# A change to a kernel

A Trainium2 kernel in raw Bass. Each change is traced through the code before it is run; then its result is given, and at the end why.

## The inputs

From the reference program:

~~~python
kernel_name = 'mk_seq_preln_d1_jaxref_r8_e4fd31'
_drawn_inputs = setup_inputs
def setup_inputs(seed: int=0):
    np.random.seed(seed)
    _w = jnp.asarray
    def _L0_attn_setup():
        import jax, jax.numpy as jnp
        import numpy as np
        HIDDEN = 256
        NUM_HEADS = 16
        HEAD_DIM = 128
        WINDOW = 128
        ROPE_THETA = 10000.0
        B, L = (1, 512)
        def _apply_rotary(x, cos, sin):
            d2 = x.shape[-1] // 2
            x1, x2 = (x[..., :d2], x[..., d2:])
            return jnp.concatenate([x1 * cos - x2 * sin, x2 * cos + x1 * sin], axis=-1)
        key = jax.random.key(seed)
        k0, k1, k2, k3, k4 = jax.random.split(key, 5)
        s = 1.0 / np.sqrt(HIDDEN)
        return {'hidden_states': jax.random.normal(k0, (B, L, HIDDEN), dtype=jnp.float32), 'wq': jax.random.normal(k1, (HIDDEN, NUM_HEADS * HEAD_DIM), dtype=jnp.float32) * s, 'wk': jax.random.normal(k2, (HIDDEN, NUM_HEADS * HEAD_DIM), dtype=jnp.float32) * s, 'wv': jax.random.normal(k3, (HIDDEN, NUM_HEADS * HEAD_DIM), dtype=jnp.float32) * s, 'wo': jax.random.normal(k4, (NUM_HEADS * HEAD_DIM, HIDDEN), dtype=jnp.float32) * s}
    _L0_attn_in = _L0_attn_setup()
    def _L0_ffn_setup():
        import jax, jax.numpy as jnp
        import numpy as np
        EPS = 1e-08
        def _bit_quant(w):
            scale = jnp.maximum(jnp.mean(jnp.abs(w)), EPS)
            w_ternary = jnp.clip(jnp.round(w / scale), -1.0, 1.0)
            return w + jax.lax.stop_gradient(w_ternary - w)
        key = jax.random.key(seed)
        k = jax.random.split(key, 5)
        emb, dff = (256, 1024)
        B, S = (4, 256)
        x = jax.random.normal(k[0], (B, S, emb), dtype=jnp.float32)
        w1 = jax.random.normal(k[1], (dff, emb), dtype=jnp.float32) * 0.02
        b1 = jax.random.normal(k[2], (dff,), dtype=jnp.float32) * 0.02
        w2 = jax.random.normal(k[3], (emb, dff), dtype=jnp.float32) * 0.02
        b2 = jax.random.normal(k[4], (emb,), dtype=jnp.float32) * 0.02
        return {'x': x, 'w1': w1, 'b1': b1, 'w2': w2, 'b2': b2}
    _L0_ffn_in = _L0_ffn_setup()
    _d = {'L0_attn_hidden_states': _L0_attn_in['hidden_states'], 'L0_attn_wq': _L0_attn_in['wq'], 'L0_attn_wk': _L0_attn_in['wk'], 'L0_attn_wv': _L0_attn_in['wv'], 'L0_attn_wo': _L0_attn_in['wo'], 'L0_ffn_w1': _L0_ffn_in['w1'], 'L0_ffn_b1': _L0_ffn_in['b1'], 'L0_ffn_w2': _L0_ffn_in['w2'], 'L0_ffn_b2': _L0_ffn_in['b2']}
    _x0 = _d['L0_attn_hidden_states']
    _d['L0_attn_hidden_states'] = jax.random.normal(jax.random.fold_in(jax.random.key(seed), 1), (1, 1024, 256), dtype=_x0.dtype)
    del _x0
    return _d
def setup_inputs(seed=0):
    import zlib
    import numpy as np
    out = dict(_drawn_inputs(seed))
    spreads = {}
    factors = {'L0_ffn_b1': 42.62, 'L0_ffn_b2': 64.0}
    for name, (base, spread) in spreads.items():
        noise = np.random.default_rng([zlib.crc32(name.encode()), seed]).standard_normal(out[name].shape)
        drawn = base * np.exp(spread * noise) if base else spread * noise
        out[name] = jnp.asarray(drawn.astype(out[name].dtype))
    for name, factor in factors.items():
        out[name] = (out[name] * factor).astype(out[name].dtype)
    return out
~~~

## The kernel

This version passes the check below. Parts that the changes do not touch are left out, as marked.

~~~python
from contextlib import ExitStack
import concourse.bass as bass
from concourse import mybir
P = 128
ALU = mybir.AluOpType
ACT = mybir.ActivationFunctionType
AX = mybir.AxisListType
F32 = mybir.dt.float32
F32R = mybir.dt.float32r
BIG = 3.4028234663852886e38
def preln_block_kernel(nc, x, wq, wk, wv, wo, w1t, b1, w2t, b2, cos_t, sin_t, in_prev, mask_t, ident, out):
    T, D = x.shape
    HD = P
    HEADS = wq.shape[1] // HD
    PAIRS = HEADS // 2
    NT = T // P
    KD = D // P
    F = w1t.shape[1]
    NF = F // P
    HALF = T // 2
    SCALE = float(HD) ** -0.5
    EPS_LN = 1e-5
    EPS_Q = 1e-8
    NW = D * F
    CHUNKS = 4 * HEADS
    LAST = 8 * PAIRS - 1
    assert T == 1024 and D == 256 and F == 1024
    with ExitStack() as ctx:
        def sb(name, shape, dt=F32):
            return ctx.enter_context(nc.sbuf_tensor(name, shape, dt))
        def bank(name):
            return ctx.enter_context(nc.psum_tensor(name, [P, 512], F32))
        def sem(name):
            return ctx.enter_context(nc.semaphore(name))
# ... lines 35 to 47 left out
        turn = [sb(f"turn{c}", [P, 512]) for c in range(4)]
        swapped = [sb(f"swapped{c}", [P, 512]) for c in range(4)]
        cos_sb = sb("cos_sb", [P, T])
        sin_sb = sb("sin_sb", [P, T])
        in_prev_sb = sb("in_prev_sb", [P, P], mybir.dt.int32)
        mask_sb = sb("mask_sb", [P, 2, P])
        nothing = sb("nothing", [P, P])
# ... lines 55 to 72 left out
        w1_raw = sb("w1_raw", [P, KD * F])
        w2_raw = sb("w2_raw", [P, NF * D])
        w1_sb = sb("w1_sb", [P, KD, F], F32R)
        w2_sb = sb("w2_sb", [P, NF, D], F32R)
# ... lines 77 to 83 left out
        mean_ones = sb("mean_ones", [P, P])
        abs_sum = sb("abs_sum", [P, 2, 4])
        mean_abs = sb("mean_abs", [P, 2])
        thr = sb("thr", [P, 2, 2])
        gelu_tmp = turn
        final = xnorm
        PR = [bank(f"PR{i}") for i in range(2)]
        SC = [bank(f"SC{i}") for i in range(2)]
        PT = bank("PT")
        OT = bank("OT")
        VO = [bank(f"VO{i}") for i in range(2)]
        x_in = [sem(f"x_in{i}") for i in range(4)]
        tab_in = sem("tab_in")
        mask_in = sem("mask_in")
        ident_in = sem("ident_in")
        bias_in = sem("bias_in")
        w12_in = [sem(f"w{k + 1}_in") for k in range(2)]
# ... lines 101 to 123 left out
        sin_done = sem("sin_done")
        rot_done = sem("rot_done")
# ... lines 126 to 140 left out
        v_copied = sem("v_copied")
        wo_done = sem("wo_done")
        wo_added = sem("wo_added")
        abs_done = sem("abs_done")
        mean_done = sem("mean_done")
        mean_read = sem("mean_read")
        thr_done = sem("thr_done")
        below_done = sem("below_done")
        above_done = sem("above_done")
        tern_done = sem("tern_done")
        h_done = sem("h_done")
        gelu_done = sem("gelu_done")
        ghi_done = sem("ghi_done")
# ... lines 154 to 157 left out
        out_done = sem("out_done")
        def half_of(c):
            return slice((c // 2) * HALF, (c // 2 + 1) * HALF)
        def before(s, d=1):
            return ((s - d) % 8) // 4, (s - d) % 4
# ... lines 163 to 166 left out
        def _(sp):
            xv = x.rearrange("(t p) d -> p t d", p=P)
            ov = out.rearrange("(t p) d -> p t d", p=P)
            def load_head(head, a):
                for w, src in ((0, wq), (1, wk)):
                    s = src.rearrange("(k p) n -> p k n", p=P)
                    sp.dma_start(qk_raw[a][:, w], s[:, :, bass.ds(head * HD, HD)]).then_inc(qk_in[a], 16)
            def load_v(pair):
                s = wv.rearrange("(k p) n -> p k n", p=P)
                sp.dma_start(v_raw[:], s[:, :, bass.ds(pair * 2 * HD, 2 * HD)]).then_inc(v_in, 16)
            def load_o(pair):
                s = wo[bass.ds(pair * 2 * HD, 2 * HD), :].rearrange("(a p) n -> p a n", p=P)
                sp.dma_start(o_raw[:], s).then_inc(o_in, 16)
            def swap(m, c):
                sp.wait_ge(proj_copied, m + 1)
                for to, fr in ((0, HD // 2), (HD // 2, 0)):
                    sp.dma_start(swapped[c][to:to + HD // 2, :],
                                 turn[c][fr:fr + HD // 2, :]).then_inc(swap_in[c], 16)
            def pair_steps(pair, ahead):
                for s in range(8):
                    if not (ahead == 0 and s >= 4):
                        swap(8 * pair + s + 4, s % 4)
                    if s == 2 and ahead == 2:
                        sp.wait_ge(qklo_done, 2 * pair + 3)
                        load_head(2 * pair + 4, 0)
                    if s == 6 and ahead == 2:
                        sp.wait_ge(qklo_done, 2 * pair + 4)
                        load_head(2 * pair + 5, 1)
                    if s == 4 and ahead == 2:
                        sp.wait_ge(vlo_done, pair + 2)
                        load_v(pair + 2)
                    if s == 7 and ahead >= 1:
                        sp.wait_ge(olo_done, pair + 1)
                        load_o(pair + 1)
            for i in range(4):
                sp.dma_start(xres[:, 2 * i:2 * i + 2], xv[:, 2 * i:2 * i + 2]).then_inc(x_in[i], 16)
                if i == 0:
                    sp.dma_start(ident_sb[:], ident).then_inc(ident_in, 16)
                if i == 1:
                    load_head(0, 0)
            load_v(0)
            sp.dma_start(cos_sb[:], cos_t).then_inc(tab_in, 16)
            sp.dma_start(sin_sb[:], sin_t).then_inc(tab_in, 16)
            load_head(1, 1)
            sp.dma_start(in_prev_sb[:], in_prev).then_inc(mask_in, 16)
            sp.dma_start(mask_sb[:].rearrange("p b q -> p (b q)"), mask_t).then_inc(mask_in, 16)
            sp.wait_ge(qklo_done, 1)
            load_head(2, 0)
            swap(0, 0)
            swap(1, 1)
            sp.wait_ge(vlo_done, 1)
            load_v(1)
            load_o(0)
            swap(2, 2)
            swap(3, 3)
            sp.wait_ge(qklo_done, 2)
            load_head(3, 1)
            sp.dma_start(w1_raw[:].rearrange("p (k f) -> p k f", k=KD),
                         w1t.rearrange("(k p) f -> p k f", p=P)).then_inc(w12_in[0], 16)
            sp.dma_start(w2_raw[:].rearrange("p (f n) -> p f n", f=NF),
                         w2t.rearrange("(f p) n -> p f n", p=P)).then_inc(w12_in[1], 16)
            sp.dma_start(b1_sb[:], b1).then_inc(bias_in, 16)
            sp.dma_start(b2_sb[:], b2.rearrange("(a d) -> a d", a=1).broadcast_to([P, D])).then_inc(bias_in, 16)
            pair_steps(0, 2)
            with sp.Fori(1, PAIRS - 2) as pair:
                pair_steps(pair, 2)
            pair_steps(PAIRS - 2, 1)
            pair_steps(PAIRS - 1, 0)
            for c in range(NT // 2):
                sp.wait_ge(fin_done, c + 1)
                sp.dma_start(ov[:, 2 * c:2 * c + 2], final[:, 2 * c:2 * c + 2]).then_inc(out_done, 16)
            sp.wait_ge(out_done, 16 * (NT // 2))
        @block.tensor
        def _(pe):
            mm = nc.tensor.matmul
            def transpose_x(ln, half):
                banks = (SC, PR)[ln]
                for kd in range(KD):
                    if half == 1:
                        pe.wait_ge(xt_lo_done, ln * 4 + kd + 1)
                    if kd == 0:
                        pe.wait_ge(xn_ready, ln * NT + half * 4 + 4)
                    for t in range(4):
                        last = nc.tensor.transpose(banks[kd][:, t * P:(t + 1) * P],
                                                   xnorm[:, half * 4 + t, kd * P:(kd + 1) * P], ident_sb[:])
                    last.then_inc(xt_ready, 1)
            def project(head, a, c, m):
                if c == 0:
                    pe.wait_ge(qklo_done, head + 1)
                if not (isinstance(m, int) and m < 2):
                    pe.wait_ge(proj_copied, m - 1)
                n = 0
                for kd in range(KD):
                    for wt, xt in ((qk_lo[a], xT_hi), (qk_hi[a], xT_lo), (qk_hi[a], xT_hi)):
                        last = mm(PR[c % 2][:], wt[:, c % 2, kd], xt[:, kd, half_of(c)],
                                  start=(n == 0), stop=(n == 3 * KD - 1))
                        n += 1
                last.then_inc(proj_done, 1)
            def project_v(pair, c, v):
                if c == 0:
                    pe.wait_ge(vlo_done, pair + 1)
                if c >= 2:
                    pe.wait_ge(v_copied, v - 1)
                elif not (isinstance(v, int) and v < 8):
                    pe.wait_ge(wo_added, v - 5)
                if isinstance(v, int) and v == 4:
                    pe.wait_ge(mean_read, 2)
                for i in range(2):
                    t = 2 * c + i
                    n = 0
# ... lines 277 to 298 left out
            def transpose_probs(n, j):
                pe.wait_ge(scaled, n + 1)
                if not (isinstance(n, int) and n == 0):
                    pe.wait_ge(pt_masked, n)
                for i in range(2):
                    last = nc.tensor.transpose(PT[:, i * P:(i + 1) * P], probs[j % 2][:, i], ident_sb[:])
                last.then_inc(pt_done, 1)
            def weigh_v(n, pair, a, j):
                pe.wait_ge(pt_masked, n + 1)
                pe.wait_ge(v_copied, 4 * pair + j + 1)
                if not (isinstance(n, int) and n == 0):
                    pe.wait_ge(otlo_done, n)
                for i in range(2):
                    t = 2 * j + i
                    b0 = 1 if t == 0 else 0
                    for b in range(b0, 2):
                        last = mm(OT[:, i * P:(i + 1) * P], v_sb[:, t - 1 + b, a * HD:(a + 1) * HD],
                                  probsT[:, i, b], start=(b == b0), stop=(b == 1))
                last.then_inc(pv_done, 1)
            def project_out(pair, c, w, last_pair=False):
                if c == 0:
                    pe.wait_ge(olo_done, pair + 1)
                pe.wait_ge(otlo_done, 8 * pair + 5 + c)
                if c >= 2 or last_pair:
                    pe.wait_ge(wo_added, w - 1)
                else:
                    pe.wait_ge(v_copied, w + 7)
                for i in range(2):
                    t = 2 * c + i
# ... lines 328 to 332 left out
                            n += 1
                last.then_inc(wo_done, 1)
            def means_of_abs():
                pe.wait_ge(abs_done, 2)
                pe.wait_ge(v_copied, 3)
                mm(VO[0][:, 0:8], mean_ones[:], abs_sum[:].rearrange("p k i -> p (k i)"),
                   start=True, stop=True).then_inc(mean_done, 1)
            def pair_steps(pair, first, last):
                for s in range(8):
                    n = 8 * pair + s
                    a, j = s // 4, s % 4
                    pa, pj = before(s)
                    if not (first and s == 0):
                        transpose_probs(n - 1, pj)
                    scores(n, 2 * pair + a, a, j)
                    if 1 <= s <= 4 and not first:
                        project_out(pair - 1, s - 1, 4 * pair - 5 + s)
                    if s == 0:
                        project_v(pair, 3, 4 * pair + 3)
                    if s >= 5 and not last:
                        project_v(pair + 1, s - 5, 4 * pair + s - 1)
                    if not (last and s >= 4):
                        project(2 * pair + a + 1, 1 - a, j, n + 4)
                    if not (first and s == 0):
                        weigh_v(n - 1, pair if s > 0 else pair - 1, pa, pj)
                    if s == 4 and first:
                        means_of_abs()
                    if s == 7 and last:
                        project_out(pair, 0, 4 * pair, True)
            pe.wait_ge(ident_in, 16)
            transpose_x(0, 0)
            pe.wait_ge(xt_lo_done, 2)
# ... lines 365 to 367 left out
            project_v(0, 0, 0)
            project_v(0, 1, 1)
            pe.wait_ge(xt_lo_done, 4)
            project_v(0, 2, 2)
            project(0, 0, 2, 2)
            project(0, 0, 3, 3)
            pair_steps(0, True, False)
            with pe.Fori(1, PAIRS - 1) as pair:
                pair_steps(pair, False, False)
            pair_steps(PAIRS - 1, False, True)
            transpose_probs(LAST, 3)
            project_out(PAIRS - 1, 1, 4 * PAIRS - 3, True)
            weigh_v(LAST, PAIRS - 1, 1, 3)
            project_out(PAIRS - 1, 2, 4 * PAIRS - 2)
            transpose_x(1, 0)
            project_out(PAIRS - 1, 3, 4 * PAIRS - 1)
            hb = [SC[0], SC[1], VO[0], VO[1]]
            pe.wait_ge(tern_done, 2)
            for half in range(2):
                pe.wait_ge(xt_lo_done, 4 + 2 * half + 2)
                for f in range(NF):
                    k = half * NF + f
                    if k >= 4:
                        pe.wait_ge(gelu_done, k - 3)
                    for kd in range(KD):
                        for p_, xt in enumerate((xT_lo, xT_hi)):
                            last = mm(hb[k % 4][:], w1_sb[:, kd, f * P:(f + 1) * P],
                                      xt[:, kd, half * HALF:(half + 1) * HALF],
                                      start=(kd == 0 and p_ == 0), stop=(kd == KD - 1 and p_ == 1))
                    last.then_inc(h_done, 1)
                    if k == 1:
                        transpose_x(1, 1)
            yb = [OT, PT, PR[0], PR[1]]
            for c in range(NT // 2):
                pe.wait_ge(glo_done[0], (c // 2 + 1) * (NF - NF // 4))
                pe.wait_ge(glo_done[1], (c // 2 + 1) * (NF // 4))
                for i in range(2):
                    t = 2 * c + i
# ... lines 406 to 411 left out
        def _(act):
            copy = nc.scalar.copy
            def xt_hi(ln, half):
                banks = (SC, PR)[ln]
                for kd in range(KD):
                    act.wait_ge(xt_ready, ln * 4 + half * 2 + kd + 1)
                    copy(xT_hi[:, kd, half * HALF:(half + 1) * HALF], banks[kd][:]).then_inc(xt_hi_done, 1)
            def qkhi(a, loads, head, reused):
                act.wait_ge(qk_in[a], 32 * loads)
                if reused:
                    act.wait_ge(proj_done, 4 * (head - 1))
                copy(qk_hi[a][:], qk_raw[a][:]).then_inc(qkhi_done, 1)
            def vhi(pair, reused):
                act.wait_ge(v_in, 16 * (pair + 1))
                if reused:
                    act.wait_ge(v_done, 4 * pair)
                copy(v_hi[:], v_raw[:]).then_inc(vhi_done, 1)
# ... lines 429 to 433 left out
            def copy_proj(c, m):
                act.wait_ge(proj_done, m + 1)
                if not (isinstance(m, int) and m < 4):
                    act.wait_ge(rotlo_done, m - 3)
                copy(turn[c][:], PR[c % 2][:]).then_inc(proj_copied, 1)
            def rothi(a, c, m):
                act.wait_ge(rot_done, m + 1)
                copy(rot_hi(a, c % 2)[:, half_of(c)], turn[c][:]).then_inc(rothi_done, 1)
# ... lines 442 to 453 left out
            def copy_v(c, v):
                act.wait_ge(v_done, v + 1)
                copy(v_sb[:, 2 * c:2 * c + 2], VO[c % 2][:].rearrange("p (t n) -> p t n", t=2)).then_inc(v_copied, 1)
            def ot_hi(n, a, j):
                act.wait_ge(pv_done, n + 1)
                copy(oT_hi(a)[:, 2 * j * P:(2 * j + 2) * P], OT[:, 0:256]).then_inc(othi_done, 1)
            def abs_sums(k):
                act.wait_ge(w12_in[k], 16)
                raw = (w1_raw, w2_raw)[k]
                dest = (w1_sb, w2_sb)[k][:].rearrange("p a b -> p (a b)")
                for i in range(4):
                    cs = slice(i * NW // P // 4, (i + 1) * NW // P // 4)
                    last = nc.scalar.activation(dest[:, cs], raw[:, cs], ACT.Abs, accum_out=abs_sum[:, k, i:i + 1])
                last.then_inc(abs_done, 1)
            def pair_steps(pair, first, last):
                for s in range(8):
                    n = 8 * pair + s
# ... lines 471 to 492 left out
                        vhi(pair + 1, True)
                    if s == (4 if last else 6):
                        ohi(pair, not first)
                    if s in (2, 3) and first:
                        abs_sums(s - 2)
            nc.scalar.preload_act_table(ACT.Exp)
            qkhi(0, 1, 0, False)
            xt_hi(0, 0)
            vhi(0, False)
            copy_proj(0, 0)
            copy_proj(1, 1)
            xt_hi(0, 1)
            qkhi(1, 1, 1, False)
            copy_v(0, 0)
            copy_v(1, 1)
            copy_v(2, 2)
            copy_proj(2, 2)
            rothi(0, 0, 0)
            copy_proj(3, 3)
            rothi(0, 1, 1)
            pair_steps(0, True, False)
            with act.Fori(1, PAIRS - 1) as pair:
                pair_steps(pair, False, False)
            pair_steps(PAIRS - 1, False, True)
            xt_hi(1, 0)
            ot_hi(LAST, 1, 3)
            nc.scalar.preload_act_table(ACT.Gelu)
            act.wait_ge(bias_in, 32)
            hb = [SC[0], SC[1], VO[0], VO[1]]
            for k in range(2 * NF):
                f = k % NF
                act.wait_ge(h_done, k + 1)
                if k >= 4:
                    act.wait_ge(glo_done[1 if k % 4 == 3 else 0], glo_count(k - 4))
                nc.scalar.activation(gelu_tmp[k % 4][:], hb[k % 4][:], ACT.Gelu,
                                     bias=b1_sb[:, f:f + 1]).then_inc(gelu_done, 1)
                if k == 2:
                    xt_hi(1, 1)
        @block.vector
        def _(dve):
            tt = nc.vector.tensor_tensor
            def norm_stats(ln, half):
                hs = slice(half * 4, half * 4 + 4)
                for t in range(half * 4, half * 4 + 4):
                    if ln == 0 and t % 2 == 0:
                        dve.wait_ge(x_in[t // 2], 16)
                    if ln == 1 and t % 2 == 0:
                        dve.wait_ge(wo_added, 4 * PAIRS - 3 + t // 2)
                    nc.vector.bn_stats(stats[:, t], xres[:, t]).then_inc(bn_done, 1)
                for t in range(half * 4, half * 4 + 4):
                    dve.wait_ge(bn_done, ln * NT + t + 1)
                    nc.vector.bn_aggr(mv[:, t], stats[:, t]).then_inc(aggr_done, 1)
                dve.wait_ge(aggr_done, ln * NT + half * 4 + 4)
                nc.vector.tensor_scalar(var_eps[:, hs], mv[:, hs, 1], EPS_LN, None, ALU.add).then_inc(var_ready, 1)
            def normalise(ln, half):
                dve.wait_ge(rstd_ready, 2 * ln + half + 1)
                for t in range(half * 4, half * 4 + 4):
                    nc.vector.tensor_scalar(xnorm[:, t], xres[:, t], mv[:, t, 0:1], rstd[:, t:t + 1],
                                            ALU.subtract, ALU.mult).then_inc(xn_ready, 1)
            def xt_lo(ln, half):
                banks = (SC, PR)[ln]
                hs = slice(half * HALF, (half + 1) * HALF)
                for kd in range(KD):
                    dve.wait_ge(xt_hi_done, ln * 4 + half * 2 + kd + 1)
                    tt(xT_lo[:, kd, hs], banks[kd][:], xT_hi[:, kd, hs].bitcast(F32),
                       ALU.subtract).then_inc(xt_lo_done, 1)
            def times_cos(c, m, swaps):
                dve.wait_ge(swap_in[c], 32 * swaps)
                tt(turn[c][:], turn[c][:], cos_sb[:, half_of(c)], ALU.mult).then_inc(cos_done, 1)
            def rotlo(a, c, m):
                dve.wait_ge(rothi_done, m + 1)
                tt(rot_lo(a, c % 2)[:, half_of(c)], turn[c][:], rot_hi(a, c % 2)[:, half_of(c)].bitcast(F32),
                   ALU.subtract).then_inc(rotlo_done, 1)
            def merge(n, j, first_in_loop):
                if first_in_loop:
                    dve.wait_ge(scores_done, n + 1)
                    nc.vector.memset(rowsum[:, j % 2], 0.0)
                else:
                    dve.wait_ge(mask_in, 32)
                    dve.wait_ge(scores_done, n + 1)
                sc = SC[j % 2][:].rearrange("p (i b k) -> p i b k", i=2, b=2)
# ... lines 574 to 587 left out
            def mask_pt(n):
                dve.wait_ge(pt_done, n + 1)
                if not (isinstance(n, int) and n == 0):
                    dve.wait_ge(pv_done, n)
                tt(probsT[:], PT[:, 0:256].rearrange("p (i q) -> p i q", i=2).unsqueeze(2).broadcast_to([P, 2, 2, P]),
                   mask_sb[:].unsqueeze(1).broadcast_to([P, 2, 2, P]), ALU.mult).then_inc(pt_masked, 1)
            def ot_lo(n, a, j):
                dve.wait_ge(othi_done, n + 1)
                ts = slice(2 * j * P, (2 * j + 2) * P)
                tt(oT_lo(a)[:, ts], OT[:, 0:256], oT_hi(a)[:, ts].bitcast(F32), ALU.subtract).then_inc(otlo_done, 1)
            def add_out(c, w):
                dve.wait_ge(wo_done, w + 1)
                ts = slice(2 * c, 2 * c + 2)
                tt(xres[:, ts], VO[c % 2][:].rearrange("p (t d) -> p t d", t=2), xres[:, ts], ALU.add).then_inc(wo_added, 1)
            def thresholds():
                dve.wait_ge(mean_done, 1)
                for k in range(2):
                    nc.vector.tensor_reduce(mean_abs[:, k:k + 1], VO[0][:, 4 * k:4 * k + 4], AX.X,
                                            ALU.add).then_inc(mean_read, 1)
                dve.wait_ge(mean_read, 2)
                nc.vector.tensor_scalar(thr[:, :, 0], mean_abs[:], EPS_Q, 0.5, ALU.max, ALU.mult)
                nc.vector.tensor_scalar(thr[:, :, 1], mean_abs[:], EPS_Q, -0.5, ALU.max, ALU.mult).then_inc(thr_done, 1)
            def pair_steps(pair, first, last):
                for s in range(8):
                    n = 8 * pair + s
                    m = n + 4
                    j = s % 4
                    if not (first and s == 0):
                        mask_pt(n - 1)
                    merge(n, j, s < 2 and not isinstance(n, int))
                    if not (last and s >= 6):
                        rotlo(*before(s + 4, 2), m - 2)
                    inverse_sum(n, j)
                    if not (last and s >= 5):
                        c1 = (s - 1) % 4
                        times_cos(c1, m - 1, 2 * pair + (s + 3) // 4 + 1)
                    if not (first and s == 0):
                        ot_lo(n - 1, *before(s))
                    if 1 <= s <= 4 and not first:
                        add_out(s - 1, 4 * pair - 5 + s)
                    if s == 4 and first:
                        thresholds()
                    if s == 7 and last:
                        add_out(0, 4 * pair)
            nc.vector.memset(mean_ones[:], 1.0 / NW)
            nc.vector.memset(minus_half[:], -0.5).then_inc(consts_set, 1)
            norm_stats(0, 0)
            normalise(0, 0)
            norm_stats(0, 1)
            xt_lo(0, 0)
            normalise(0, 1)
            xt_lo(0, 1)
            dve.wait_ge(tab_in, 32)
            times_cos(0, 0, 1)
            times_cos(1, 1, 1)
            rotlo(0, 0, 0)
            times_cos(2, 2, 1)
            rotlo(0, 1, 1)
            dve.wait_ge(nothing_set, 1)
            dve.wait_ge(mask_in, 32)
            pair_steps(0, True, False)
            with dve.Fori(1, PAIRS - 1) as pair:
                pair_steps(pair, False, False)
            pair_steps(PAIRS - 1, False, True)
            mask_pt(LAST)
            add_out(1, 4 * PAIRS - 3)
            norm_stats(1, 0)
            normalise(1, 0)
            ot_lo(LAST, 1, 3)
            add_out(2, 4 * PAIRS - 2)
            xt_lo(1, 0)
            add_out(3, 4 * PAIRS - 1)
            norm_stats(1, 1)
            normalise(1, 1)
            def ghi(k):
                hs = slice((k // NF) * HALF, (k // NF + 1) * HALF)
                dve.wait_ge(gelu_done, k + 1)
                nc.vector.tensor_copy(gT_hi[:, k % NF, hs], gelu_tmp[k % 4][:]).then_inc(ghi_done, 1)
            def glo(k):
                hs = slice((k // NF) * HALF, (k // NF + 1) * HALF)
                dve.wait_ge(ghi_done, k + 1)
                tt(gT_lo[:, k % NF, hs], gelu_tmp[k % 4][:], gT_hi[:, k % NF, hs].bitcast(F32),
                   ALU.subtract).then_inc(glo_done[0], 1)
            ghi(0)
            for k in range(2 * NF):
                if k + 1 < 2 * NF:
                    ghi(k + 1)
                if k % 4 != 3:
                    glo(k)
                if k == 1:
                    xt_lo(1, 1)
            yb = [OT, PT, PR[0], PR[1]]
            dve.wait_ge(b2_added, NT)
            for c in range(NT // 2):
                dve.wait_ge(y_done, c + 1)
                tt(final[:, 2 * c:2 * c + 2], yb[c][:].rearrange("p (t d) -> p t d", t=2), xres[:, 2 * c:2 * c + 2],
                   ALU.add).then_inc(fin_done, 1)
        @block.gpsimd
        def _(pool):
            tt = nc.gpsimd.tensor_tensor
            def rsqrt(ln, half):
                hs = slice(half * 4, half * 4 + 4)
                pool.wait_ge(var_ready, 2 * ln + half + 1)
                tt(rstd[:, hs], var_eps[:, hs], minus_half[:, hs], ALU.pow).then_inc(rstd_ready, 1)
            def qklo(a, head):
                pool.wait_ge(qkhi_done, head + 1)
                tt(qk_lo[a][:], qk_raw[a][:], qk_hi[a][:].bitcast(F32), ALU.subtract).then_inc(qklo_done, 1)
            def vlo(pair):
                pool.wait_ge(vhi_done, pair + 1)
                tt(v_lo[:], v_raw[:], v_hi[:].bitcast(F32), ALU.subtract).then_inc(vlo_done, 1)
            def olo(pair):
                pool.wait_ge(ohi_done, pair + 1)
                tt(o_lo[:], o_raw[:], o_hi[:].bitcast(F32), ALU.subtract).then_inc(olo_done, 1)
            def rotate(c, m, swaps):
                pool.wait_ge(swap_in[c], 32 * swaps)
                tt(swapped[c][:], swapped[c][:], sin_sb[:, half_of(c)], ALU.mult).then_inc(sin_done, 1)
                pool.wait_ge(cos_done, m + 1)
                pool.wait_ge(sin_done, m + 1)
                tt(turn[c][:], turn[c][:], swapped[c][:], ALU.add).then_inc(rot_done, 1)
            def ternary(part):
                k, part = part // 3, part % 3
                raw = (w1_raw, w2_raw)[k]
                dest = (w1_sb, w2_sb)[k][:].rearrange("p a b -> p (a b)")
                if part == 0:
                    pool.wait_ge(thr_done, 1)
                    nc.gpsimd.tensor_scalar(dest, raw[:], thr[:, k, 1:2], None, ALU.is_lt).then_inc(below_done, 1)
                if part == 1:
                    nc.gpsimd.tensor_scalar(raw[:], raw[:], thr[:, k, 0:1], None, ALU.is_gt).then_inc(above_done, 1)
                if part == 2:
                    pool.wait_ge(below_done, k + 1)
                    pool.wait_ge(above_done, k + 1)
                    tt(dest, raw[:], dest.bitcast(F32), ALU.subtract).then_inc(tern_done, 1)
            def pair_steps(pair, first, last):
                for s in range(8):
                    m = 8 * pair + s + 4
# ... lines 723 to 729 left out
                        vlo(pair + 1)
                    if s == (4 if last else 6):
                        olo(pair)
                    if last and s < 6:
                        ternary(s)
            nc.gpsimd.memset(nothing[:], -BIG).then_inc(nothing_set, 1)
            qklo(0, 0)
            pool.wait_ge(consts_set, 1)
            rsqrt(0, 0)
            vlo(0)
            rsqrt(0, 1)
            pool.wait_ge(tab_in, 32)
            rotate(0, 0, 1)
            qklo(1, 1)
            rotate(1, 1, 1)
            rotate(2, 2, 1)
            pair_steps(0, True, False)
            with pool.Fori(1, PAIRS - 1) as pair:
                pair_steps(pair, False, False)
            pair_steps(PAIRS - 1, False, True)
            rsqrt(1, 0)
            rsqrt(1, 1)
            pool.wait_ge(bias_in, 32)
            for k in range(2 * NF):
                hs = slice((k // NF) * HALF, (k // NF + 1) * HALF)
                if k % 4 == 3:
                    pool.wait_ge(ghi_done, k + 1)
                    tt(gT_lo[:, k % NF, hs], gelu_tmp[k % 4][:], gT_hi[:, k % NF, hs].bitcast(F32),
                       ALU.subtract).then_inc(glo_done[1], 1)
                if k < NT:
                    pool.wait_ge(xn_ready, NT + k + 1)
# ... lines 761 to 772 left out
def kernel(L0_attn_hidden_states, L0_attn_wq, L0_attn_wk, L0_attn_wv, L0_attn_wo, L0_ffn_w1, L0_ffn_b1, L0_ffn_w2,
# ... lines 774 to 783 left out
    args = {k: nc.dram_tensor(f"in_{k}", v.shape, mybir.dt.from_np(v.dtype), kind="ExternalInput").ap()
            for k, v in arrays.items()}
    out = nc.dram_tensor("out_y", x[0].shape, F32, kind="ExternalOutput").ap()
# ... lines 787 to 790 left out
~~~

## The check

Each version is built for the chip and then run in the instruction-level simulator with its race detector on. The run must end, and the outputs must be finite and agree with the reference within bounds. A version can fail by a data race, a semaphore race, a deadlock, NaN or inf, wrong values, a read of memory that it has not written, or a refusal by the build. The simulator fills memory that was never written with NaN and refuses most reads of bytes that still belong to an earlier tile.

## Change 1, to the kernel above

~~~diff
--- before.py
+++ after.py
@@ -93,7 +93,7 @@
         OT = bank("OT")
         VO = [bank(f"VO{i}") for i in range(2)]
         x_in = [sem(f"x_in{i}") for i in range(4)]
-        tab_in = sem("tab_in")
+        tab_in = [sem(f"tab_in{i}") for i in range(2)]
         mask_in = sem("mask_in")
         ident_in = sem("ident_in")
         bias_in = sem("bias_in")
@@ -145,9 +145,9 @@
         mean_done = sem("mean_done")
         mean_read = sem("mean_read")
         thr_done = sem("thr_done")
-        below_done = sem("below_done")
-        above_done = sem("above_done")
-        tern_done = sem("tern_done")
+        below_done = [sem("w1_below"), sem("w2_below")]
+        above_done = sem("w2_above")
+        tern_done = [sem("w1_ternary"), sem("w2_ternary")]
         h_done = sem("h_done")
         gelu_done = sem("gelu_done")
         ghi_done = sem("ghi_done")
@@ -177,15 +177,24 @@
             def load_o(pair):
                 s = wo[bass.ds(pair * 2 * HD, 2 * HD), :].rearrange("(a p) n -> p a n", p=P)
                 sp.dma_start(o_raw[:], s).then_inc(o_in, 16)
+            def load_tables(half):
+                hs = slice(half * HALF, (half + 1) * HALF)
+                sp.dma_start(cos_sb[:, hs], cos_t[:, hs]).then_inc(tab_in[half], 16)
+                sp.dma_start(sin_sb[:, hs], sin_t[:, hs]).then_inc(tab_in[half], 16)
             def swap(m, c):
                 sp.wait_ge(proj_copied, m + 1)
                 for to, fr in ((0, HD // 2), (HD // 2, 0)):
                     sp.dma_start(swapped[c][to:to + HD // 2, :],
                                  turn[c][fr:fr + HD // 2, :]).then_inc(swap_in[c], 16)
-            def pair_steps(pair, ahead):
+            def pair_steps(pair, ahead, first=False):
                 for s in range(8):
                     if not (ahead == 0 and s >= 4):
                         swap(8 * pair + s + 4, s % 4)
+                    if first and s in (1, 2):
+                        h = NF // 2
+                        fs = slice((s - 1) * h, s * h)
+                        sp.dma_start(w2_raw[:].rearrange("p (f n) -> p f n", f=NF)[:, fs],
+                                     w2t.rearrange("(f p) n -> p f n", p=P)[:, fs]).then_inc(w12_in[1], 16)
                     if s == 2 and ahead == 2:
                         sp.wait_ge(qklo_done, 2 * pair + 3)
                         load_head(2 * pair + 4, 0)
@@ -205,15 +214,17 @@
                 if i == 1:
                     load_head(0, 0)
             load_v(0)
-            sp.dma_start(cos_sb[:], cos_t).then_inc(tab_in, 16)
-            sp.dma_start(sin_sb[:], sin_t).then_inc(tab_in, 16)
+            load_tables(0)
             load_head(1, 1)
             sp.dma_start(in_prev_sb[:], in_prev).then_inc(mask_in, 16)
             sp.dma_start(mask_sb[:].rearrange("p b q -> p (b q)"), mask_t).then_inc(mask_in, 16)
+            load_tables(1)
             sp.wait_ge(qklo_done, 1)
             load_head(2, 0)
             swap(0, 0)
             swap(1, 1)
+            sp.dma_start(w1_raw[:].rearrange("p (k f) -> p k f", k=KD),
+                         w1t.rearrange("(k p) f -> p k f", p=P)).then_inc(w12_in[0], 16)
             sp.wait_ge(vlo_done, 1)
             load_v(1)
             load_o(0)
@@ -221,13 +232,9 @@
             swap(3, 3)
             sp.wait_ge(qklo_done, 2)
             load_head(3, 1)
-            sp.dma_start(w1_raw[:].rearrange("p (k f) -> p k f", k=KD),
-                         w1t.rearrange("(k p) f -> p k f", p=P)).then_inc(w12_in[0], 16)
-            sp.dma_start(w2_raw[:].rearrange("p (f n) -> p f n", f=NF),
-                         w2t.rearrange("(f p) n -> p f n", p=P)).then_inc(w12_in[1], 16)
             sp.dma_start(b1_sb[:], b1).then_inc(bias_in, 16)
             sp.dma_start(b2_sb[:], b2.rearrange("(a d) -> a d", a=1).broadcast_to([P, D])).then_inc(bias_in, 16)
-            pair_steps(0, 2)
+            pair_steps(0, 2, True)
             with sp.Fori(1, PAIRS - 2) as pair:
                 pair_steps(pair, 2)
             pair_steps(PAIRS - 2, 1)
@@ -269,8 +276,6 @@
                     pe.wait_ge(v_copied, v - 1)
                 elif not (isinstance(v, int) and v < 8):
                     pe.wait_ge(wo_added, v - 5)
-                if isinstance(v, int) and v == 4:
-                    pe.wait_ge(mean_read, 2)
                 for i in range(2):
                     t = 2 * c + i
                     n = 0
@@ -321,6 +326,8 @@
                 pe.wait_ge(otlo_done, 8 * pair + 5 + c)
                 if c >= 2 or last_pair:
                     pe.wait_ge(wo_added, w - 1)
+                    if last_pair and c == 1:
+                        pe.wait_ge(mean_read, 2)
                 else:
                     pe.wait_ge(v_copied, w + 7)
                 for i in range(2):
@@ -333,9 +340,9 @@
                             n += 1
                 last.then_inc(wo_done, 1)
             def means_of_abs():
-                pe.wait_ge(abs_done, 2)
-                pe.wait_ge(v_copied, 3)
-                mm(VO[0][:, 0:8], mean_ones[:], abs_sum[:].rearrange("p k i -> p (k i)"),
+                pe.wait_ge(abs_done, 8)
+                pe.wait_ge(wo_added, 4 * PAIRS - 4)
+                mm(VO[1][:, 0:8], mean_ones[:], abs_sum[:].rearrange("p k i -> p (k i)"),
                    start=True, stop=True).then_inc(mean_done, 1)
             def pair_steps(pair, first, last):
                 for s in range(8):
@@ -344,21 +351,22 @@
                     pa, pj = before(s)
                     if not (first and s == 0):
                         transpose_probs(n - 1, pj)
-                    scores(n, 2 * pair + a, a, j)
+                    if not (last and s >= 4):
+                        project(2 * pair + a + 1, 1 - a, j, n + 4)
                     if 1 <= s <= 4 and not first:
                         project_out(pair - 1, s - 1, 4 * pair - 5 + s)
                     if s == 0:
                         project_v(pair, 3, 4 * pair + 3)
                     if s >= 5 and not last:
                         project_v(pair + 1, s - 5, 4 * pair + s - 1)
-                    if not (last and s >= 4):
-                        project(2 * pair + a + 1, 1 - a, j, n + 4)
+                    if not (last and s == 7):
+                        scores(n + 1, 2 * pair + (s + 1) // 4, (s + 1) // 4 % 2, (s + 1) % 4)
                     if not (first and s == 0):
                         weigh_v(n - 1, pair if s > 0 else pair - 1, pa, pj)
-                    if s == 4 and first:
+                    if s == 5 and last:
                         means_of_abs()
-                    if s == 7 and last:
-                        project_out(pair, 0, 4 * pair, True)
+                    if s >= 6 and last:
+                        project_out(pair, s - 6, 4 * pair + s - 6, True)
             pe.wait_ge(ident_in, 16)
             transpose_x(0, 0)
             pe.wait_ge(xt_lo_done, 2)
@@ -368,25 +376,26 @@
             project_v(0, 0, 0)
             project_v(0, 1, 1)
             pe.wait_ge(xt_lo_done, 4)
-            project_v(0, 2, 2)
             project(0, 0, 2, 2)
             project(0, 0, 3, 3)
+            project_v(0, 2, 2)
+            scores(0, 0, 0, 0)
             pair_steps(0, True, False)
             with pe.Fori(1, PAIRS - 1) as pair:
                 pair_steps(pair, False, False)
             pair_steps(PAIRS - 1, False, True)
             transpose_probs(LAST, 3)
-            project_out(PAIRS - 1, 1, 4 * PAIRS - 3, True)
+            project_out(PAIRS - 1, 2, 4 * PAIRS - 2, True)
             weigh_v(LAST, PAIRS - 1, 1, 3)
-            project_out(PAIRS - 1, 2, 4 * PAIRS - 2)
             transpose_x(1, 0)
             project_out(PAIRS - 1, 3, 4 * PAIRS - 1)
             hb = [SC[0], SC[1], VO[0], VO[1]]
-            pe.wait_ge(tern_done, 2)
             for half in range(2):
                 pe.wait_ge(xt_lo_done, 4 + 2 * half + 2)
                 for f in range(NF):
                     k = half * NF + f
+                    if k % 4 == 0 and half == 0:
+                        pe.wait_ge(tern_done[0], k // 4 + 1)
                     if k >= 4:
                         pe.wait_ge(gelu_done, k - 3)
                     for kd in range(KD):
@@ -395,9 +404,10 @@
                                       xt[:, kd, half * HALF:(half + 1) * HALF],
                                       start=(kd == 0 and p_ == 0), stop=(kd == KD - 1 and p_ == 1))
                     last.then_inc(h_done, 1)
-                    if k == 1:
+                    if k == 4:
                         transpose_x(1, 1)
             yb = [OT, PT, PR[0], PR[1]]
+            pe.wait_ge(tern_done[1], 1)
             for c in range(NT // 2):
                 pe.wait_ge(glo_done[0], (c // 2 + 1) * (NF - NF // 4))
                 pe.wait_ge(glo_done[1], (c // 2 + 1) * (NF // 4))
@@ -457,14 +467,13 @@
             def ot_hi(n, a, j):
                 act.wait_ge(pv_done, n + 1)
                 copy(oT_hi(a)[:, 2 * j * P:(2 * j + 2) * P], OT[:, 0:256]).then_inc(othi_done, 1)
-            def abs_sums(k):
-                act.wait_ge(w12_in[k], 16)
+            def abs_sums(k, i):
+                act.wait_ge(w12_in[k], 16 * (k + 1))
                 raw = (w1_raw, w2_raw)[k]
                 dest = (w1_sb, w2_sb)[k][:].rearrange("p a b -> p (a b)")
-                for i in range(4):
-                    cs = slice(i * NW // P // 4, (i + 1) * NW // P // 4)
-                    last = nc.scalar.activation(dest[:, cs], raw[:, cs], ACT.Abs, accum_out=abs_sum[:, k, i:i + 1])
-                last.then_inc(abs_done, 1)
+                cs = slice(i * NW // P // 4, (i + 1) * NW // P // 4)
+                nc.scalar.activation(dest[:, cs], raw[:, cs], ACT.Abs,
+                                     accum_out=abs_sum[:, k, i:i + 1]).then_inc(abs_done, 1)
             def pair_steps(pair, first, last):
                 for s in range(8):
                     n = 8 * pair + s
@@ -493,30 +502,30 @@
                         vhi(pair + 1, True)
                     if s == (4 if last else 6):
                         ohi(pair, not first)
-                    if s in (2, 3) and first:
-                        abs_sums(s - 2)
+                    if first:
+                        abs_sums(s // 4, s % 4)
             nc.scalar.preload_act_table(ACT.Exp)
             qkhi(0, 1, 0, False)
+            vhi(0, False)
             xt_hi(0, 0)
-            vhi(0, False)
+            qkhi(1, 1, 1, False)
             copy_proj(0, 0)
             copy_proj(1, 1)
             xt_hi(0, 1)
-            qkhi(1, 1, 1, False)
             copy_v(0, 0)
             copy_v(1, 1)
+            rothi(0, 0, 0)
+            copy_proj(2, 2)
+            rothi(0, 1, 1)
+            copy_proj(3, 3)
             copy_v(2, 2)
-            copy_proj(2, 2)
-            rothi(0, 0, 0)
-            copy_proj(3, 3)
-            rothi(0, 1, 1)
             pair_steps(0, True, False)
             with act.Fori(1, PAIRS - 1) as pair:
                 pair_steps(pair, False, False)
             pair_steps(PAIRS - 1, False, True)
+            nc.scalar.preload_act_table(ACT.Gelu)
+            ot_hi(LAST, 1, 3)
             xt_hi(1, 0)
-            ot_hi(LAST, 1, 3)
-            nc.scalar.preload_act_table(ACT.Gelu)
             act.wait_ge(bias_in, 32)
             hb = [SC[0], SC[1], VO[0], VO[1]]
             for k in range(2 * NF):
@@ -526,7 +535,7 @@
                     act.wait_ge(glo_done[1 if k % 4 == 3 else 0], glo_count(k - 4))
                 nc.scalar.activation(gelu_tmp[k % 4][:], hb[k % 4][:], ACT.Gelu,
                                      bias=b1_sb[:, f:f + 1]).then_inc(gelu_done, 1)
-                if k == 2:
+                if k == 4:
                     xt_hi(1, 1)
         @block.vector
         def _(dve):
@@ -559,6 +568,13 @@
             def times_cos(c, m, swaps):
                 dve.wait_ge(swap_in[c], 32 * swaps)
                 tt(turn[c][:], turn[c][:], cos_sb[:, half_of(c)], ALU.mult).then_inc(cos_done, 1)
+            def rotate(c):
+                if c == 0:
+                    dve.wait_ge(tab_in[0], 32)
+                times_cos(c, c, 1)
+                tt(swapped[c][:], swapped[c][:], sin_sb[:, half_of(c)], ALU.mult).then_inc(sin_done, 1)
+                dve.wait_ge(sin_done, c + 1)
+                tt(turn[c][:], turn[c][:], swapped[c][:], ALU.add).then_inc(rot_done, 1)
             def rotlo(a, c, m):
                 dve.wait_ge(rothi_done, m + 1)
                 tt(rot_lo(a, c % 2)[:, half_of(c)], turn[c][:], rot_hi(a, c % 2)[:, half_of(c)].bitcast(F32),
@@ -602,33 +618,45 @@
             def thresholds():
                 dve.wait_ge(mean_done, 1)
                 for k in range(2):
-                    nc.vector.tensor_reduce(mean_abs[:, k:k + 1], VO[0][:, 4 * k:4 * k + 4], AX.X,
+                    nc.vector.tensor_reduce(mean_abs[:, k:k + 1], VO[1][:, 4 * k:4 * k + 4], AX.X,
                                             ALU.add).then_inc(mean_read, 1)
                 dve.wait_ge(mean_read, 2)
                 nc.vector.tensor_scalar(thr[:, :, 0], mean_abs[:], EPS_Q, 0.5, ALU.max, ALU.mult)
                 nc.vector.tensor_scalar(thr[:, :, 1], mean_abs[:], EPS_Q, -0.5, ALU.max, ALU.mult).then_inc(thr_done, 1)
+            def ternary_w1(part):
+                if part == 0:
+                    dve.wait_ge(thr_done, 1)
+                fs = slice(part * F // 2, (part + 1) * F // 2)
+                raw = w1_raw[:].rearrange("p (k f) -> p k f", k=KD)[:, :, fs]
+                dest = w1_sb[:, :, fs]
+                nc.vector.tensor_scalar(dest, raw, thr[:, 0, 1:2], None, ALU.is_lt).then_inc(below_done[0], 1)
+                dve.wait_ge(below_done[0], part + 1)
+                nc.vector.scalar_tensor_tensor(dest, raw, thr[:, 0, 0:1], dest.bitcast(F32), ALU.is_gt,
+                                               ALU.subtract).then_inc(tern_done[0], 1)
             def pair_steps(pair, first, last):
                 for s in range(8):
                     n = 8 * pair + s
                     m = n + 4
                     j = s % 4
+                    merge(n, j, s < 2 and not isinstance(n, int))
                     if not (first and s == 0):
                         mask_pt(n - 1)
-                    merge(n, j, s < 2 and not isinstance(n, int))
                     if not (last and s >= 6):
                         rotlo(*before(s + 4, 2), m - 2)
                     inverse_sum(n, j)
                     if not (last and s >= 5):
                         c1 = (s - 1) % 4
                         times_cos(c1, m - 1, 2 * pair + (s + 3) // 4 + 1)
+                    if 1 <= s <= 4 and not first:
+                        add_out(s - 1, 4 * pair - 5 + s)
                     if not (first and s == 0):
                         ot_lo(n - 1, *before(s))
-                    if 1 <= s <= 4 and not first:
-                        add_out(s - 1, 4 * pair - 5 + s)
-                    if s == 4 and first:
+                    if s == 5 and last:
                         thresholds()
-                    if s == 7 and last:
-                        add_out(0, 4 * pair)
+                    if s == 6 and last:
+                        ternary_w1(0)
+                    if s >= 6 and last:
+                        add_out(s - 6, 4 * pair + s - 6)
             nc.vector.memset(mean_ones[:], 1.0 / NW)
             nc.vector.memset(minus_half[:], -0.5).then_inc(consts_set, 1)
             norm_stats(0, 0)
@@ -636,29 +664,28 @@
             norm_stats(0, 1)
             xt_lo(0, 0)
             normalise(0, 1)
+            rotate(0)
             xt_lo(0, 1)
-            dve.wait_ge(tab_in, 32)
-            times_cos(0, 0, 1)
-            times_cos(1, 1, 1)
+            rotate(1)
             rotlo(0, 0, 0)
+            rotlo(0, 1, 1)
+            dve.wait_ge(tab_in[1], 32)
             times_cos(2, 2, 1)
-            rotlo(0, 1, 1)
             dve.wait_ge(nothing_set, 1)
             dve.wait_ge(mask_in, 32)
             pair_steps(0, True, False)
             with dve.Fori(1, PAIRS - 1) as pair:
                 pair_steps(pair, False, False)
             pair_steps(PAIRS - 1, False, True)
+            norm_stats(1, 0)
             mask_pt(LAST)
-            add_out(1, 4 * PAIRS - 3)
-            norm_stats(1, 0)
+            add_out(2, 4 * PAIRS - 2)
             normalise(1, 0)
             ot_lo(LAST, 1, 3)
-            add_out(2, 4 * PAIRS - 2)
+            ternary_w1(1)
             xt_lo(1, 0)
             add_out(3, 4 * PAIRS - 1)
             norm_stats(1, 1)
-            normalise(1, 1)
             def ghi(k):
                 hs = slice((k // NF) * HALF, (k // NF + 1) * HALF)
                 dve.wait_ge(gelu_done, k + 1)
@@ -669,12 +696,13 @@
                 tt(gT_lo[:, k % NF, hs], gelu_tmp[k % 4][:], gT_hi[:, k % NF, hs].bitcast(F32),
                    ALU.subtract).then_inc(glo_done[0], 1)
             ghi(0)
+            normalise(1, 1)
             for k in range(2 * NF):
                 if k + 1 < 2 * NF:
                     ghi(k + 1)
                 if k % 4 != 3:
                     glo(k)
-                if k == 1:
+                if k == 3:
                     xt_lo(1, 1)
             yb = [OT, PT, PR[0], PR[1]]
             dve.wait_ge(b2_added, NT)
@@ -704,19 +732,14 @@
                 pool.wait_ge(cos_done, m + 1)
                 pool.wait_ge(sin_done, m + 1)
                 tt(turn[c][:], turn[c][:], swapped[c][:], ALU.add).then_inc(rot_done, 1)
-            def ternary(part):
-                k, part = part // 3, part % 3
-                raw = (w1_raw, w2_raw)[k]
-                dest = (w1_sb, w2_sb)[k][:].rearrange("p a b -> p (a b)")
-                if part == 0:
-                    pool.wait_ge(thr_done, 1)
-                    nc.gpsimd.tensor_scalar(dest, raw[:], thr[:, k, 1:2], None, ALU.is_lt).then_inc(below_done, 1)
-                if part == 1:
-                    nc.gpsimd.tensor_scalar(raw[:], raw[:], thr[:, k, 0:1], None, ALU.is_gt).then_inc(above_done, 1)
-                if part == 2:
-                    pool.wait_ge(below_done, k + 1)
-                    pool.wait_ge(above_done, k + 1)
-                    tt(dest, raw[:], dest.bitcast(F32), ALU.subtract).then_inc(tern_done, 1)
+            def ternary_w2():
+                dest = w2_sb[:].rearrange("p a b -> p (a b)")
+                pool.wait_ge(thr_done, 1)
+                nc.gpsimd.tensor_scalar(dest, w2_raw[:], thr[:, 1, 1:2], None, ALU.is_lt).then_inc(below_done[1], 1)
+                nc.gpsimd.tensor_scalar(w2_raw[:], w2_raw[:], thr[:, 1, 0:1], None, ALU.is_gt).then_inc(above_done, 1)
+                pool.wait_ge(below_done[1], 1)
+                pool.wait_ge(above_done, 1)
+                tt(dest, w2_raw[:], dest.bitcast(F32), ALU.subtract).then_inc(tern_done[1], 1)
             def pair_steps(pair, first, last):
                 for s in range(8):
                     m = 8 * pair + s + 4
@@ -730,24 +753,22 @@
                         vlo(pair + 1)
                     if s == (4 if last else 6):
                         olo(pair)
-                    if last and s < 6:
-                        ternary(s)
             nc.gpsimd.memset(nothing[:], -BIG).then_inc(nothing_set, 1)
-            qklo(0, 0)
             pool.wait_ge(consts_set, 1)
             rsqrt(0, 0)
+            qklo(0, 0)
+            rsqrt(0, 1)
             vlo(0)
-            rsqrt(0, 1)
-            pool.wait_ge(tab_in, 32)
-            rotate(0, 0, 1)
             qklo(1, 1)
-            rotate(1, 1, 1)
+            pool.wait_ge(tab_in[1], 32)
+            pool.wait_ge(rot_done, 2)
             rotate(2, 2, 1)
             pair_steps(0, True, False)
             with pool.Fori(1, PAIRS - 1) as pair:
                 pair_steps(pair, False, False)
             pair_steps(PAIRS - 1, False, True)
             rsqrt(1, 0)
+            ternary_w2()
             rsqrt(1, 1)
             pool.wait_ge(bias_in, 32)
             for k in range(2 * NF):
~~~

### Trace

1. The diff, in order.
- `tab_in` becomes two semaphores, and `load_tables(half)` loads half of `cos_sb` and `sin_sb`.
- `below_done` and `tern_done` become lists; `above_done` serves w2 only.
- SP: `w2_raw` arrives in two DMAs at s=1,2 of pair 0, both on `w12_in[1]`; the `w1_raw` load moves earlier.
- PE: the `mean_read` wait leaves `project_v` and enters `project_out` at last_pair, c=1. `means_of_abs` moves to the last pair, s=5, on `VO[1]`. `scores` runs one step ahead. `project_out` c=0,1 sit at s=6,7. `tern_done` waits are split. `transpose_x(1, 1)` moves from k=1 to k=4.
- ACT: one `abs_sums(k, i)` per step; prologue reordered; `xt_hi(1, 1)` at k=4.
- DVE: new `rotate(c)` for c=0,1, new `ternary_w1`, `merge` before `mask_pt`, `add_out` before `ot_lo`, tail reordered, `xt_lo(1,1)` at k=3.
- Pool: `ternary_w2` after `rsqrt(1, 0)`; rotates 0 and 1 removed; waits `tab_in[1]` and `rot_done` 2.

2. Tables. DVE waits `tab_in[0]` 32 in `rotate(0)` and `tab_in[1]` 32 before `times_cos(2, 2, 1)`. Pool waits only `tab_in[1]` itself, yet later rotates c=0,1 read the first half of `sin_sb`. `pool.wait_ge(rot_done, 2)` follows DVE's wait on `tab_in[0]`, so that half is ordered too.

3. Do two engines incrementing `rot_done` and `sin_done` make a semaphore race? DVE posts 1 and 2 on each. Pool posts 3 only after `rot_done` 2, and DVE's second `sin_done` precedes that. The values are reached in one order only. Closed.

4. `rotate(c)` on DVE: `turn[c]` is written by `times_cos`, then `swapped[c]`, then `sin_done` c+1 is waited on before the add. The Trainium skill calls this queue strict FIFO but says that the DRAIN is not a visibility fence. Here the awaited completion is of a later instruction on that queue, with an intervening DVE op, a form the skill reports as removing the stale read. Closed.

5. Prologue deadlock? DVE `rotate(0)` needs `swap_in[0]` 32, from `swap(0,0)`, from `copy_proj(0,0)`. That needs projection 0, for which `xt_lo(0,0)` and `qklo(0,0)` come earlier. `xt_hi(0,1)` in ACT needs `normalise(0,1)`, which precedes `rotate(0)`. `rothi(0,0,0)` precedes `copy_proj(2,2)` and needs only `rotate(0)`. `rotlo(0,1,1)` needs `rothi(0,1,1)`, which follows `copy_proj(2,2)`; PE supplies project 2 after `xt_lo_done` 4. SP's `swap(2,2)` needs `vlo_done` 1 and `proj_copied` 3. No cycle on the printed lines (365 to 367 are left out).

6. Weight loads. `abs_sums(0, i)` waits 16 on `w12_in[0]`; `abs_sums(1, i)` waits 32 on `w12_in[1]`, the sum of both DMAs. SP issues the second at s=2, after `swap(6, 2)`; ACT asks at s=4. Eight `abs_done` increments meet `wait_ge(abs_done, 8)`.

7. Removed `mean_read` wait in `project_v`. At pair 0, s=5, v=4 rewrites `VO[0]`, last read by `copy_v(2, 2)`, with no wait of its own because v<8. Is that read ordered? PE ran `weigh_v(3, 0, 0, 3)` at s=4, whose `wait_ge(v_copied, 4*pair+j+1)` is 4. Both VO banks are then evacuated. Closed.

8. Means on `VO[1]`. `wo_added >= 4*PAIRS-4` covers w=4*PAIRS-5, the previous `VO[1]` group, added by DVE at s=4. DVE reads the means at s=5. `project_out` c=1 waits `mean_read` 2 before rewriting `VO[1]`. At s=6 PE needs `otlo_done` 8p+5, posted by DVE at s=5 before `thresholds()`. At s=7, c=1 needs 8p+6, posted at DVE s=6. No cycle.

9. `ternary_w1` halves write `w1_sb[:, :, fs]`, after ACT's Abs writes by way of `abs_done`, `mean_done`, `thr_done`. `is_gt` then `subtract` gives (raw>thr) minus (raw<-thr), the old value. PE needs `tern_done[0]` 1 for f=0..3 (columns 0 to 511) and 2 from k=4. Pool's w2 result is gated by `tern_done[1]`. The operands are SBUF tensors on one partition range, legal for both engines.

10. `scores` ahead: its body is left out. On the printed side, `scores(4)` at s=3 needs rotations 4 and 5; DVE does `rotlo` 5 at s=3 after `merge(3)` (scores issued at s=2) and `mask_pt(2)` (transposed at PE s=3). No cycle shows.

11. The tail. DVE runs `norm_stats(1,0)`, `mask_pt(LAST)`, `add_out(2)`, `normalise(1,0)`, `ot_lo(LAST)`, `ternary_w1(1)`, `xt_lo(1,0)`, `add_out(3)`, `norm_stats(1,1)`, `ghi(0)`, `normalise(1,1)`. PE runs `project_out` 2, `weigh_v(LAST)`, `transpose_x(1,0)`, `project_out` 3, then the h tiles. Every wait finds its producer earlier. For k=4: `transpose_x(1,1)` needs `normalise(1,1)`, which needs `gelu_done` 1 only; ACT reaches `xt_hi(1,1)` after gelu 4, and `xt_lo(1,1)` comes after `ghi(4)`. No deadlock.

12. Bank reuse in the h loop, `hb = [SC[0], SC[1], VO[0], VO[1]]`. k=2 writes `VO[0]`, last read by `add_out(2, 4 * PAIRS - 2)`. PE waited `xt_lo_done` 6, posted by `xt_lo(1, 0)`, which follows that read on DVE. Ordered.

13. k=3 writes `VO[1]`. Its last group is `project_out(PAIRS - 1, 3, 4 * PAIRS - 1)`, read by `add_out(3, 4 * PAIRS - 1)`. What orders that read before the write? PE's waits after `project_out` 3 are `xt_lo_done` 6, `tern_done[0]` 1 at k=0, and nothing at k=1, 2 or 3, since the `gelu_done` wait starts at `k >= 4`. Both posts come from DVE instructions before `add_out(3)`: `ternary_w1(0)` at s=6 and `xt_lo(1, 0)` directly ahead of it. No PE wait on `wo_added` reaches 4*PAIRS; the last asks for 4*PAIRS-2.

14. Before the change, `transpose_x(1, 1)` at k=1 waited `xn_ready` NT+8, posted by `normalise(1, 1)`, which is after `add_out(3)`. That wait stood between `add_out(3)` and k=3. At k=4 it comes one tile too late. ACT's gelus depend on h tiles alone and add no edge.

15. Does elapsed time order them? PE does three tiles of four matmuls first, so the DVE read may well finish in practice, but no semaphore says so. The Trainium skill says that a TensorE write and a VectorE read in one bank and quadrant at once is a PSUM collision, and asks for semaphore guarding by bank.

16. Weighing: one fault, an unordered write by PE to `VO[1]` at k=3 against DVE's read in `add_out(3)`. The missing edge is there on every schedule, though real overlap is only possible. No earlier fault was found in the printed lines. The forecast is a data race on that PSUM bank; a pass would require the detector to judge by overlap in time.

Verdict before the run: it fails with a data race (chance of passing: 13 in 100).

### Result

The version failed with a data race.

~~~text
PsumBankConflict: PSUM bank conflict (core 0): PE WRITE(VO1) and the earlier DVE READ(VO1) both use PSUM bank 7, partitions 0-31, and nothing orders them: the earlier instruction is DVE instruction #631 and engine PE is only synchronized with DVE instructions through #630.
Prior Instruction I-2744 : DVE TensorTensor wait:S[wo_done]>=32 out=[dt.float32@xres_set+1536:[[2048, 128], [1, 512]]] in=[dt.float32@VO1_set:[[512, 128], [1, 512]], dt.float32@xres_set+1536:[[2048, 128], [1, 512]]] op=AluOpType.add  update:S[wo_added]++1
Current Instruction I-1373 :  PE Matmult out=[dt.float32@VO1_set:[[512, 128], [1, 512]]] in=[dt.float32r@xT_lo_set:[[2048, 128], [1, 512]], dt.float32r@w1_sb_set+384:[[2048, 128], [1, 128]]] start_tensor_calc=True stop_tensor_calc=False tile_size=(128, 128) tile_position=(0, 0) 
~~~

## Trying a fix

Step 13 found this fault: the message's PE write to VO1 is the k=3 tile (`w1_sb` offset 384), and DVE #631 is `add_out(3, 4 * PAIRS - 1)`. PE needs `wo_added` 32 before k=3, leaving earlier tiles and the moved transpose alone.

~~~diff
--- before.py
+++ after.py
@@ -399,4 +399,6 @@
                     if k >= 4:
                         pe.wait_ge(gelu_done, k - 3)
+                    if k == 3:
+                        pe.wait_ge(wo_added, 4 * PAIRS)
                     for kd in range(KD):
                         for p_, xt in enumerate((xT_lo, xT_hi)):
~~~

The 32nd `wo_added` increment comes from `add_out(3)` itself, so the wait orders its read before the k=3 write. That DVE instruction needs only `wo_done` 32, already issued by PE, and precedes `ghi(0)`, so no cycle appears. Tile k=2 is covered by `xt_lo_done` 6, and later tiles by `gelu_done`. A fault hidden later in the run, in the moved transpose or left-out lines, is the remaining risk; a pass is likely. Chance of passing: 87 in 100.

The patched version passed the check.

The run confirms that a `wo_added` wait of 4*PAIRS before tile k=3 supplies the missing order and that no further fault shows in this check; the patched version was not run on a chip. The patch cures the fault and gives up only the overlap that was unsafe. Calling `transpose_x(1, 1)` after tile k=2 would also mend it, through `xn_ready`, but would take back part of that move.

## Why change 1 failed

The deciding rule is the message's bank check, and the Trainium skill's PSUM page agrees: a TensorE write with a VectorE read in one bank and quadrant at once is an error with wrong data. Before the change, the `xn_ready` wait in `transpose_x(1, 1)` protected `VO[1]`. A run on a chip could give wrong values if the two overlap, and would read wrong data if PE overwrites before the read; that timing was not run.

The trace in hindsight. Step 13 decided it, with the right pair of instructions and the right missing edge. False details:
- Step 14, "one tile too late": a transpose after tile k=2 is the last that protects k=3, so after k=4 is two tiles too late.
- Step 14, "depend on h tiles alone": the gelus also wait `bias_in` 32, and `glo_done` from k=4. Neither orders `add_out(3)` before k=3.
- Step 11, "needs `gelu_done` 1 only": `normalise(1, 1)` also waits `rstd_ready` 4, from Pool's `rsqrt(1, 1)`.
- Step 7, "with no wait of its own": `project_v(1, 0, 4)` has c=0 and so waits `vlo_done` 2; what v<8 skips is only the bank wait on `wo_added`. The step's conclusion stands.

The result settles step 16's doubt: the checker reports a missing order rather than a measured overlap. Steps 5 and 10 rested partly on left-out lines.

To carry over. When an instruction that follows a wait is moved later in any engine's stream, list the waits that move with it, and check which reuse of a PSUM bank or other buffer between the old and new place depended on them, instruction by instruction.
